# A change to a kernel

A Trainium2 kernel in Tile for eight cores. Each change is traced through the code before it is run; then its result is given, and at the end why.

## The inputs

From the reference program:

~~~python
kernel_name = 'mk_metaformer_d1_conv_nchw384_0df0a3'
~~~

The reference program's inputs, by name, type and shape, before any split over the cores:

~~~text
x: bfloat16 [8, 384, 32, 32]
L0_conv_qkv_w: bfloat16 [384, 1152]
L0_conv_qkv_b: bfloat16 [1152]
L0_conv_proj_w: bfloat16 [384, 384]
L0_conv_proj_b: bfloat16 [384]
L0_conv_mlp_w1: bfloat16 [2, 192]
L0_conv_mlp_b1: bfloat16 [192]
L0_conv_mlp_w2: bfloat16 [192, 8]
L0_conv_mlp_b2: bfloat16 [8]
L0_ffn_W1: bfloat16 [1536, 384]
L0_ffn_b1: bfloat16 [1536]
L0_ffn_W2: bfloat16 [384, 1536]
L0_ffn_b2: bfloat16 [384]
~~~

## The kernel

This version passes the check below. Lines that stand in the diff are not repeated here, as marked.

~~~python
from contextlib import ExitStack
import ml_dtypes
import numpy as np
import concourse.bass as bass
from concourse import mybir
from concourse.libnrt import PhysicalAddress, get_dma_mask_from_physical, logical_to_physical_core_id
F = mybir.dt.float32
B = mybir.dt.bfloat16
ACT = mybir.ActivationFunctionType
ALU = mybir.AluOpType
AX = mybir.AxisListType
ET = mybir.EngineType
LIM = 127.99999
SC = 48.0 ** -0.5
def input_shard_spec():
    return {"x": (("core_a", "core_b", "hbm"), None, None, None)}
def fl(ap):
# ... lines 18 to 24 stand in the diff
    x = ins["x"]
    qkv_w, qkv_b = ins["L0_conv_qkv_w"], ins["L0_conv_qkv_b"]
    proj_w, proj_b = ins["L0_conv_proj_w"], ins["L0_conv_proj_b"]
    mw1, mb1, mw2 = ins["L0_conv_mlp_w1"], ins["L0_conv_mlp_b1"], ins["L0_conv_mlp_w2"]
    W1, b1, W2, b2 = ins["L0_ffn_W1"], ins["L0_ffn_b1"], ins["L0_ffn_W2"], ins["L0_ffn_b2"]
    egrid = nc.dram_tensor("egrid", [8, 4032], B)
# ... lines 31 to 170 stand in the diff
                in_=proj_w[:, :].rearrange("(j e d) n -> e d j n", e=2, d=48)[hh])
        gm = c.tile([128, 2], F, name="gm")
# ... lines 173 to 232 stand in the diff
        ous = {}
        def norm_a(j, n, pv):
            ou = w.tile([128, 512], B, name="ou", tag="ou")
            nc.vector.tensor_copy(ou[:], pv[:])
            ous[j, n] = ou
        def norm_b(j, n):
            ou = ous[j, n]
            lp = psM.tile([128, 512], F, name="lp", tag="mi")
            for q in range(4):
                nc.tensor.matmul(lp[:, 2 * q:2 * q + 2], lhsT=ou[:, q * 128:(q + 1) * 128], rhs=sel[:],
# ... lines 243 to 264 stand in the diff
            nc.vector.tensor_reduce(nm2[:, 0:5], ps[:, 0:380].rearrange("p (g f) -> p g f", g=5), AX.X, ALU.add)
        def bin_scale(nm, cnt):
            nc.vector.tensor_scalar(nm[:], nm[:], 1.0 / cnt, None, op0=ALU.mult)
        def bin_apply(wt, g, gs, nm):
# ... lines 269 to 276 stand in the diff
            ps = psM.tile([128, 512], F, name="psp", tag="mi")
            sl = slice(n * 512, (n + 1) * 512)
            for j in range(4):
                nc.tensor.matmul(ps[:], lhsT=wp[:, j, m * 128:(m + 1) * 128], rhs=oT[j][:, sl],
                                 start=(j == 0), stop=(j == 3))
# ... lines 282 to 374 stand in the diff
            mx1 = c.tile([128, 1], F, name="mx1" + tag)
            nc.vector.tensor_reduce(mx1[:], mx[:], AX.X, ALU.max)
            tp = psM.tile([128, 512], F, name="tpg", tag="mi")
            nc.tensor.transpose(tp[0:1, 0:128], mx1[:], idf[:])
            g = c.tile([1, 4], F, name="g" + tag)
            nc.vector.tensor_reduce(g[:, 0:1], tp[0:1, 0:128], AX.X, ALU.max)
            nc.vector.tensor_scalar(g[:, 1:2], g[:, 0:1], 1e-5, 1.0 / 128.0, op0=ALU.add, op1=ALU.mult)
            nc.vector.reciprocal(g[:, 2:3], g[:, 1:2])
            gb = psM.tile([128, 512], F, name="gb", tag="mi")
            nc.tensor.matmul(gb[:, 0:1], lhsT=onesf[0:1, :], rhs=g[:, 2:3], start=True, stop=True)
            s = c.tile([128, 1], F, name="s" + tag)
            if mult is None:
                nc.vector.tensor_copy(s[:], gb[:, 0:1])
            else:
                nc.vector.tensor_tensor(s[:], gb[:, 0:1], mult[:], op=ALU.mult)
            return s
        y = lt.tile([128, 12, 1024], B, name="y")
        mx = c.tile([128, 24], F, name="mx")
# ... lines 393 to 399 stand in the diff
                                     start=(k == 0), stop=(k == 2))
# ... lines 401 to 410 stand in the diff
            for o in range(3):
                for n in range(2):
                    nc.tensor.matmul(accs(o, n), lhsT=w2t[:, m, o * 128:(o + 1) * 128], rhs=y[:, m, n * 512:(n + 1) * 512],
                                     start=(m == 0), stop=(m == 11))
        z = lt.tile([128, 3, 1024], F, name="z")
        mz = c.tile([128, 6], F, name="mz")
        for o in range(3):
            for n in range(2):
                sl = slice(n * 512, (n + 1) * 512)
                nc.scalar.activation(z[:, o, sl], accs(o, n), ACT.Identity, bias=b2f[:, o:o + 1])
                nc.vector.tensor_reduce(mz[:, 2 * o + n:2 * o + n + 1], z[:, o, sl], AX.X, ALU.max, apply_absolute_value=True)
        s2 = gscale(mz, msk, "2")
        ob = [c.tile([128, 1024], B, name=f"ob{o}") for o in range(3)]
        for o in range(3):
            nc.vector.tensor_scalar(z[:, o], z[:, o], s2[:, 0:1], LIM, op0=ALU.mult, op1=ALU.min)
            nc.vector.scalar_tensor_tensor(ob[o][:], in0=z[:, o], scalar=-LIM, in1=t[:, o], op0=ALU.max, op1=ALU.add)
        ev = [lt.tile([128, 8, 1024], B, name=f"ev{o}") for o in range(3)]
        with tc.collective(replica_groups=[list(range(8))], shared_outs=[e[:] for e in ev], sems=3) as cc:
            for arm in tc.SwitchCoreId([ET.Pool], n=512):
                r = arm.logical % 8
                dst = logical_to_physical_core_id(arm.logical - r, arm.node_id_4, trn_type="TRN2")
                pa = PhysicalAddress.from_phys(dst)
                mask = get_dma_mask_from_physical(arm.pa.phys, dst)
                total = 0
                for q in range(8):
                    pq = logical_to_physical_core_id(arm.logical - r + q, arm.node_id_4, trn_type="TRN2")
                    total += bin(get_dma_mask_from_physical(pq, dst)).count("1")
                for o in range(3):
                    cc.remote_dma(ev[o][:, r], ob[o][:], remote_sem=cc.sems[o], pid=pa.pnc, routing_id=pa.rid,
                                  dma_engine_mask=mask)
                if r == 0:
                    for o in range(3):
                        cc.wait_inc(cc.sems[o], total, acquire=[ev[o][:]])
        for k in tc.Switch({ET.SP: pid}, 8):
            if k == 0:
                for o in range(3):
                    for r in range(0, 8, 4):
                        nc.sync.dma_start(out=outs[0][r:r + 4, o * 128:(o + 1) * 128].rearrange("r p h w -> p r (h w)"),
                                          in_=ev[o][:, r:r + 4])
~~~

## The check

Each version is built for the chip and then run in the instruction-level simulator with its race detector on. The run must end, and the outputs must be finite and agree with the reference within bounds. A version can fail by a data race, a semaphore race, a deadlock, NaN or inf, wrong values, a read of memory that it has not written, or a refusal by the build. The simulator fills memory that was never written with NaN and refuses most reads of bytes that still belong to an earlier tile. Tile gives a tile its slot at its first write; tiles of one tag take their slots in the order in which the code first writes them, while other ready work may be reordered; a deadlock over slots is found when the kernel is built. The race detector takes semaphore waits and drains, with what follows from them, as order. Queue order serves between TensorE's matmuls and transposes, except in the row-tile case below; on another engine it does not order a compute instruction's write after an earlier compute instruction's read, whatever the distance. It also counts as data races, when nothing orders them, two engines on one PSUM bank and 32-partition quadrant, reads included; two matmuls from different row tiles of one tiling mode into one bank and quadrant; and two Pool instructions in which different Q7 cores both read or both write the same 16 partitions, the cores being counted from each operand's start partition. A wait on an engine's compute instruction covers its earlier compute instructions. Most reads of SBUF or PSUM bytes last written under another tensor's name are refused, padding included.

## Change 1, to the kernel above

~~~diff
--- before.py
+++ after.py
@@ -18,7 +18,7 @@
     return ap.rearrange("p a b -> p (a b)")
 def _consts():
     u, cc = np.meshgrid(31.0 - np.arange(63), 31.0 - np.arange(64), indexing="ij")
-    rel = np.stack([u.reshape(-1), cc.reshape(-1)]).astype(ml_dtypes.bfloat16)
+    rel = np.stack([u.reshape(-1), cc.reshape(-1), np.full(4032, 31.0)]).astype(ml_dtypes.bfloat16)
     return rel
 def kernel(tc, ins, outs):
     nc = tc.nc
@@ -31,140 +31,213 @@
     pidm = nc.inline_tensor(np.array([[1.0]] * 5 + [[0.0]] * 3, dtype=np.float32), "ffnmask")
     reld = nc.inline_tensor(_consts(), "reltab")
     idd = nc.inline_tensor(np.eye(128, dtype=np.float32), "ident")
+    idbd = nc.inline_tensor(np.eye(128).astype(ml_dtypes.bfloat16), "identb")
     pid = nc.sync.partition_id()
     with tc.sbuf_pool(name="c", bufs=1) as c, tc.sbuf_pool(name="w", bufs=2) as w, \
-            tc.psum_pool(name="s", bufs=2) as psS, tc.psum_pool(name="pv", bufs=2) as psV, \
-            tc.psum_pool(name="mi", bufs=2) as psM, ExitStack() as st:
+            tc.psum_pool(name="s", bufs=3) as psS, tc.psum_pool(name="pv", bufs=1) as psV, \
+            tc.psum_pool(name="mi", bufs=1) as psM, ExitStack() as st:
         early = st.enter_context(ExitStack())
         ep = early.enter_context(tc.sbuf_pool(name="early", bufs=1))
-        rel = ep.tile([2, 4032], B, name="rel")
-        nc.sync.dma_start(out=rel[:], in_=reld[:, :])
-        w1s = c.tile([2, 192], B, name="w1s")
-        nc.scalar.dma_start(out=w1s[:], in_=mw1[:, :])
-        mbb = c.tile([128, 2], B, name="mbb")
-        nc.scalar.dma_start(out=mbb[:, 0:1], in_=mb1[0:128].unsqueeze(1))
-        for e in range(2):
-            nc.scalar.dma_start(out=mbb[64 * e:64 * e + 64, 1:2], in_=mb1[128:192].unsqueeze(1))
+        ms = st.enter_context(tc.manual_schedule(
+            engines={ET.PE, ET.Activation, ET.DVE, ET.Pool, ET.SP}))
+        rel = ep.tile([3, 4032], B, name="rel")
+        nc.scalar.dma_start(out=rel[:], in_=reld[:, :])
+        w1s = c.tile([3, 192], B, name="w1s")
+        nc.scalar.dma_start(out=w1s[0:2], in_=mw1[:, :])
+        nc.scalar.dma_start(out=w1s[2:3], in_=mb1[:].unsqueeze(0))
+        nc.scalar.preload_act_table_set("gelu_and_others")
         xt = c.tile([128, 3, 1024], B, name="xt")
         xv = x[0].rearrange("(k p) h w -> p k (h w)", p=128)
         for n in range(2):
             nc.sync.dma_start(out=xt[:, :, n * 512:(n + 1) * 512], in_=xv[:, :, n * 512:(n + 1) * 512])
-        idf = c.tile([128, 128], F, name="idf")
-        nc.scalar.dma_start(out=idf[:], in_=idd[:, :])
-        wraw = c.tile([128, 3, 1152], B, name="wraw")
-        wqv = qkv_w[:, :].rearrange("(k p) n -> p k n", p=128)
-        nc.sync.dma_start(out=wraw[:], in_=wqv)
+        idb = c.tile([128, 128], B, name="idb")
+        nc.sync.dma_start(out=idb[:], in_=idbd[:, :])
         w2b = c.tile([128, 3, 8], B, name="w2b")
         nc.vector.memset(w2b[:], 0.0)
-        nc.scalar.dma_start(out=w2b[:, 0], in_=mw2[0:128, :])
-        nc.scalar.dma_start(out=w2b[0:64, 1], in_=mw2[128:192, :])
-        nc.scalar.dma_start(out=w2b[64:128, 2], in_=mw2[128:192, :])
-        bqb = c.tile([128, 4], B, name="bqb")
+        wraw = c.tile([128, 3, 1152], B, name="wraw")
+        nc.sync.dma_start(out=wraw[:], in_=qkv_w[:, :].rearrange("(k p) n -> p k n", p=128))
+        nc.sync.dma_start(out=w2b[:, 0], in_=mw2[0:128, :])
+        nc.sync.dma_start(out=w2b[0:64, 1], in_=mw2[128:192, :])
+        nc.sync.dma_start(out=w2b[64:128, 2], in_=mw2[128:192, :])
+        bqb = c.tile([128, 8], B, name="bqb")
         nc.vector.memset(bqb[:], 0.0)
         for hh in range(2):
-            nc.scalar.dma_start(
-                out=bqb[hh * 64:hh * 64 + 48, :],
+            nc.sync.dma_start(
+                out=bqb[hh * 64:hh * 64 + 48, 0:4],
                 in_=qkv_b[0:384].rearrange("(j e d) -> e d j", e=2, d=48)[hh])
-        bv = c.tile([1, 384], B, name="bv")
-        nc.scalar.dma_start(out=bv[:], in_=qkv_b[768:1152].unsqueeze(0))
-        small = c.tile([128, 18], B, name="small")
-        nc.scalar.dma_start(out=small[:, 0:3], in_=proj_b[:].rearrange("(k p) -> p k", p=128))
-        nc.scalar.dma_start(out=small[:, 3:6], in_=b2[:].rearrange("(k p) -> p k", p=128))
-        nc.scalar.dma_start(out=small[:, 6:18], in_=b1[:].rearrange("(k p) -> p k", p=128))
-        msk = c.tile([128, 1], F, name="msk")
-        nc.sync.dma_start(out=msk[:], in_=pidm[bass.ds(pid, 1), :].broadcast_to([128, 1]))
+        idf = c.tile([128, 128], F, name="idf")
+        nc.sync.dma_start(out=idf[:], in_=idd[:, :])
         w1t = c.tile([128, 3, 1536], B, name="w1t")
         nc.sync.dma_start_transpose(out=w1t[:], in_=W1[:, :])
         w2t = c.tile([128, 12, 384], B, name="w2t")
         nc.sync.dma_start_transpose(out=w2t[:], in_=W2[:, :])
+        for hh in range(2):
+            nc.sync.dma_start(
+                out=bqb[hh * 64:hh * 64 + 48, 4:8],
+                in_=qkv_b[768:1152].rearrange("(j e d) -> e d j", e=2, d=48)[hh])
+        small = c.tile([128, 18], B, name="small")
+        nc.sync.dma_start(out=small[:, 0:3], in_=proj_b[:].rearrange("(k p) -> p k", p=128))
+        nc.sync.dma_start(out=small[:, 3:6], in_=b2[:].rearrange("(k p) -> p k", p=128))
+        nc.sync.dma_start(out=small[:, 6:18], in_=b1[:].rearrange("(k p) -> p k", p=128))
+        msk = c.tile([128, 1], F, name="msk")
+        nc.sync.dma_start(out=msk[:], in_=pidm[bass.ds(pid, 1), :].broadcast_to([128, 1]))
         ones = c.tile([128, 128], B, name="ones")
         nc.vector.memset(ones[:], 1.0)
         onesf = c.tile([1, 128], F, name="onesf")
         nc.vector.memset(onesf[:], 1.0)
-        mbf = c.tile([128, 2], F, name="mbf")
-        nc.vector.tensor_copy(mbf[:], mbb[:])
+        mhalf = c.tile([128, 4], F, name="mhalf")
+        nc.vector.memset(mhalf[:], -0.5)
+        w2f = c.tile([128, 3, 32], F, name="w2f")
+        nc.vector.memset(w2f[:], 0.0)
+        qT = [c.tile([128, 1024], B, name=f"qT{j}") for j in range(4)]
+        kT = [c.tile([128, 1024], B, name=f"kT{j}") for j in range(4)]
+        vs = [c.tile([128, 8, 2, 64], B, name=f"vs{j}") for j in range(4)]
+        wqk = [c.tile([128, 3, 2, 2, 64], B, name=f"wqk{j}") for j in range(4)]
+        for j in range(4):
+            nc.vector.memset(wqk[j][:, :, :, :, 48:64], 0.0)
+            nc.vector.memset(vs[j][:, :, :, 48:64], 1.0)
+        wp = c.tile([128, 4, 384], B, name="wp")
+        nc.gpsimd.memset(wp[:], 0.0)
+        xn = c.tile([128, 3, 1024], B, name="xn", tag="xn")
         hidA = ep.tile([128, 4, 1008], F, name="hidA")
         hidB = ep.tile([128, 2, 1008], F, name="hidB")
-        for n in range(4):
+        def relmm(i):
             ps = psS.tile([128, 2, 512], F, name="ps", tag="s")
             for m in range(2):
-                nc.tensor.matmul(ps[:, m, 0:504], lhsT=w1s[:, 0:128],
-                                 rhs=rel[:, n * 1008 + m * 504:n * 1008 + m * 504 + 504], start=True, stop=True)
-            nc.scalar.activation(hidA[:, n].rearrange("p (m f) -> p m f", m=2),
-                                 ps[:, :, 0:504], ACT.Gelu, bias=mbf[:, 0:1], scale=1.0 / 31.0)
-        for n in range(2):
-            ps = psS.tile([128, 2, 512], F, name="ps", tag="s")
+                if i < 4:
+                    nc.tensor.matmul(ps[:, m, 0:504], lhsT=w1s[:, 0:128],
+                                     rhs=rel[:, i * 1008 + m * 504:i * 1008 + m * 504 + 504], start=True, stop=True)
+                else:
+                    for e in range(2):
+                        o = (2 * e + i - 4) * 1008 + m * 504
+                        nc.tensor.matmul(ps[64 * e:64 * e + 64, m, 0:504], lhsT=w1s[:, 128:192],
+                                         rhs=rel[:, o:o + 504], start=True, stop=True, skip_group_check=True)
+            dst = hidA[:, i] if i < 4 else hidB[:, i - 4]
+            nc.scalar.activation(dst.rearrange("p (m f) -> p m f", m=2), ps[:, :, 0:504], ACT.Gelu, scale=1.0 / 31.0)
+        gp = []
+        def gridmm(kc):
+            if not gp:
+                gp.append(psV.tile([128, 512], F, name="gp0", tag="pv"))
+                gp.append(psM.tile([128, 512], F, name="gp1", tag="mi"))
             for m in range(2):
-                for e in range(2):
-                    o = (2 * e + n) * 1008 + m * 504
-                    nc.tensor.matmul(ps[64 * e:64 * e + 64, m, 0:504], lhsT=w1s[:, 128:192],
-                                     rhs=rel[:, o:o + 504], start=True, stop=True, skip_group_check=True)
-            nc.scalar.activation(hidB[:, n].rearrange("p (m f) -> p m f", m=2),
-                                 ps[:, :, 0:504], ACT.Gelu, bias=mbf[:, 1:2], scale=1.0 / 31.0)
-        w2f = c.tile([128, 3, 32], F, name="w2f")
-        nc.vector.memset(w2f[:], 0.0)
-        nc.vector.tensor_copy(w2f[:, :, 0:8], w2b[:])
-        gp = [psV.tile([128, 512], F, name=f"gp{m}", tag="pv") for m in range(2)]
-        for m in range(2):
-            for kc in range(2):
                 for q in range(4):
                     hid = hidA[:, q] if kc == 0 else hidB[:, q % 2]
                     nc.tensor.matmul(gp[m][32 * q:32 * q + 32, 0:504], lhsT=w2f[:, 0 if kc == 0 else 1 + q // 2],
                                      rhs=hid[:, m * 504:m * 504 + 504],
                                      start=(kc == 0), stop=(kc == 1), skip_group_check=True)
-        nc.scalar.preload_act_table_set("natural_log_exp_and_others")
-        def ln_stats(src, n, eps, sq, tag):
-            sl = slice(n * 512, (n + 1) * 512)
-            mps = psM.tile([128, 512], F, name="mps", tag="mi")
-            vps = psM.tile([128, 512], F, name="vps", tag="mi")
-            for k in range(3):
-                nc.tensor.matmul(mps[:], lhsT=ones[:], rhs=src[:, k, sl], start=(k == 0), stop=(k == 2))
-            for k in range(3):
-                nc.tensor.matmul(vps[:], lhsT=ones[:], rhs=sq[:, k], start=(k == 0), stop=(k == 2))
-            mean = w.tile([128, 512], F, name="mean", tag="mean")
-            nc.vector.tensor_scalar(mean[:], mps[:], 1.0 / 384.0, None, op0=ALU.mult)
-            m2 = w.tile([128, 512], F, name="m2", tag="m2")
-            nc.vector.tensor_tensor(m2[:], mean[:], mean[:], op=ALU.mult)
-            var = w.tile([128, 512], F, name="var", tag="var")
-            nc.vector.scalar_tensor_tensor(var[:], in0=vps[:], scalar=1.0 / 384.0, in1=m2[:],
-                                           op0=ALU.mult, op1=ALU.subtract)
-            nc.vector.tensor_scalar(var[:], var[:], 0.0, eps, op0=ALU.max, op1=ALU.add)
-            nc.scalar.activation(var[:], var[:], ACT.Ln)
-            rs = w.tile([128, 512], B, name="rs", tag="rs")
-            nc.scalar.activation(rs[:], var[:], ACT.Exp, scale=-0.5)
-            return mean, rs
-        def ln_apply(src, dst, n, mean, rs):
-            sl = slice(n * 512, (n + 1) * 512)
-            d = w.tile([128, 3, 512], B, name="d", tag="d")
-            nc.vector.tensor_tensor(d[:], src[:, :, sl], mean[:].unsqueeze(1).broadcast_to([128, 3, 512]), op=ALU.subtract)
-            nc.vector.tensor_tensor(dst[:, :, sl], d[:], rs[:].unsqueeze(1).broadcast_to([128, 3, 512]), op=ALU.mult)
-        xn = c.tile([128, 3, 1024], B, name="xn", tag="xn")
-        sts = []
-        for n in range(2):
+        def ln_sq(src, n):
             sq = w.tile([128, 3, 512], B, name="sq", tag="sq")
             sl = slice(n * 512, (n + 1) * 512)
-            (nc.vector if n == 0 else nc.gpsimd).tensor_tensor(sq[:], xt[:, :, sl], xt[:, :, sl], op=ALU.mult)
-            sts.append(ln_stats(xt, n, 1e-6, sq, str(n)))
-        for n in range(2):
-            ln_apply(xt, xn, n, *sts[n])
-        wqk = [c.tile([128, 3, 2, 2, 64], B, name=f"wqk{j}") for j in range(4)]
-        for j in range(4):
-            nc.gpsimd.memset(wqk[j][:], 0.0)
+            nc.vector.tensor_tensor(sq[:], src[:, :, sl], src[:, :, sl], op=ALU.mult)
+            return sq
+        def ln_sum(src, n, sq, pool, tag):
+            ps = pool.tile([128, 512], F, name="lns", tag=tag)
+            for i in range(4):
+                for k in range(3):
+                    o = n * 512 + i * 128
+                    nc.tensor.matmul(ps[:, i:i + 1], lhsT=src[:, k, o:o + 128], rhs=ones[:, 0:1],
+                                     start=(k == 0), stop=(k == 2), skip_group_check=True)
+            for i in range(4):
+                for k in range(3):
+                    nc.tensor.matmul(ps[:, 4 + i:5 + i], lhsT=sq[:, k, i * 128:(i + 1) * 128], rhs=ones[:, 0:1],
+                                     start=(k == 0), stop=(k == 2), skip_group_check=True)
+            return ps
+        def ln_small(ps, eps):
+            s8 = w.tile([128, 8], F, name="s8", tag="s8")
+            nc.vector.tensor_scalar(s8[:], ps[:, 0:8], 1.0 / 384.0, None, op0=ALU.mult)
+            hl = w.tile([128, 12], B, name="hl", tag="hl")
+            nc.vector.tensor_copy(hl[:, 0:4], s8[:, 0:4])
+            nc.vector.tensor_tensor(hl[:, 4:8], s8[:, 0:4], hl[:, 0:4], op=ALU.subtract)
+            m2 = w.tile([128, 4], F, name="m2", tag="m2")
+            nc.vector.tensor_tensor(m2[:], s8[:, 0:4], s8[:, 0:4], op=ALU.mult)
+            var = w.tile([128, 4], F, name="var", tag="var")
+            nc.vector.tensor_tensor(var[:], s8[:, 4:8], m2[:], op=ALU.subtract)
+            nc.vector.tensor_scalar(var[:], var[:], 0.0, eps, op0=ALU.max, op1=ALU.add)
+            nc.gpsimd.tensor_tensor(hl[:, 8:12], var[:], mhalf[:], op=ALU.pow)
+            return hl
+        def bcol(ap):
+            return ap.broadcast_to([128, 128])
+        def ln_bm(hl, mb):
+            for i in range(4):
+                o = mb[:, i * 128:(i + 1) * 128]
+                nc.tensor.matmul(o, lhsT=bcol(hl[:, i:i + 1]), rhs=idb[:], start=True, stop=False, skip_group_check=True)
+                nc.tensor.matmul(o, lhsT=bcol(hl[:, 4 + i:5 + i]), rhs=idb[:], start=False, stop=True, skip_group_check=True)
+        def ln_br(hl, rb):
+            for i in range(4):
+                nc.tensor.matmul(rb[:, i * 128:(i + 1) * 128], lhsT=bcol(hl[:, 8 + i:9 + i]), rhs=idb[:],
+                                 start=True, stop=True, skip_group_check=True)
+        def ln_d(src, n, mb):
+            d = w.tile([128, 3, 512], B, name="d", tag="d")
+            nc.vector.tensor_tensor(d[:], src[:, :, n * 512:(n + 1) * 512], mb.unsqueeze(1).broadcast_to([128, 3, 512]),
+                                    op=ALU.subtract)
+            return d
+        def ln_r(rb, act):
+            rs = w.tile([128, 512], B, name="rs", tag="rs")
+            if act:
+                nc.scalar.activation(rs[:], rb, ACT.Copy)
+            else:
+                nc.vector.tensor_copy(rs[:], rb)
+            return rs
+        def ln_m(dst, n, d, rs):
+            nc.vector.tensor_tensor(dst[:, :, n * 512:(n + 1) * 512], d[:], rs[:].unsqueeze(1).broadcast_to([128, 3, 512]),
+                                    op=ALU.mult)
+        def wpad(j):
             for t in range(2):
                 nc.gpsimd.tensor_copy(wqk[j][:, :, t, :, 0:48],
                                       wraw[:, :, t * 384 + j * 96:t * 384 + j * 96 + 96].rearrange("p k (e d) -> p k e d", e=2))
+        def rev(n):
+            hi = 1023 - n * 512
+            lo = hi - 512
+            return slice(hi, lo if lo >= 0 else None, -1)
+        def qk_mm(j, t, n, ps):
+            for k in range(3):
+                nc.tensor.matmul(ps, lhsT=fl(wqk[j][:, k, t]), rhs=xn[:, k, n * 512:(n + 1) * 512],
+                                 start=(k == 0), stop=(k == 2))
+        warm = c.tile([128, 512], B, name="warm")
+        nc.vector.memset(warm[:], 1.0)
+        wps = psM.tile([128, 512], F, name="wps", tag="mi")
+        for i in range(6):
+            nc.tensor.matmul(wps[:], lhsT=ones[:], rhs=warm[:], start=True, stop=True)
         bqf = c.tile([128, 4], F, name="bqf")
-        nc.vector.tensor_copy(bqf[:], bqb[:])
+        relmm(0)
+        relmm(1)
+        relmm(2)
+        sq0 = ln_sq(xt, 0)
+        st0 = ln_sum(xt, 0, sq0, psM, "mi")
+        sq1 = ln_sq(xt, 1)
+        hl0 = ln_small(st0, 1e-6)
+        relmm(3)
+        st1 = ln_sum(xt, 1, sq1, psV, "pv")
+        relmm(4)
+        relmm(5)
+        mb0 = psS.tile([128, 2, 512], F, name="mb0", tag="s")
+        ln_bm(hl0, mb0[:, 0])
+        d0 = ln_d(xt, 0, mb0[:, 0])
+        ln_br(hl0, mb0[:, 1])
+        rs0 = ln_r(mb0[:, 1], False)
+        ln_m(xn, 0, d0, rs0)
+        wpad(0)
+        hl1 = ln_small(st1, 1e-6)
+        nc.vector.tensor_copy(bqf[:], bqb[:, 0:4])
+        nc.scalar.preload_act_table_set("natural_log_exp_and_others")
+        kq0 = psS.tile([128, 2, 512], F, name="kq0", tag="s")
+        qk_mm(0, 1, 0, kq0[:, 0])
+        nc.scalar.activation(kT[0][:, 0:512], kq0[:, 0], ACT.Copy)
+        qk_mm(0, 0, 0, kq0[:, 1])
+        nc.scalar.activation(qT[0][:, rev(0)], kq0[:, 1], ACT.Identity, bias=bqf[:, 0:1])
+        nc.vector.tensor_copy(w2f[:, :, 0:8], w2b[:])
+        mb1 = psS.tile([128, 2, 512], F, name="mb1", tag="s")
+        ln_bm(hl1, mb1[:, 0])
+        d1 = ln_d(xt, 1, mb1[:, 0])
+        ln_br(hl1, mb1[:, 1])
+        rs1 = ln_r(mb1[:, 1], False)
+        ln_m(xn, 1, d1, rs1)
+        gridmm(0)
+        gridmm(1)
+        for j in range(1, 4):
+            wpad(j)
         smf = c.tile([128, 18], F, name="smf")
-        nc.vector.tensor_copy(smf[:], small[:])
         pbf, b2f, b1f = smf[:, 0:3], smf[:, 3:6], smf[:, 6:18]
-        idb = c.tile([128, 128], B, name="idb")
-        nc.vector.tensor_copy(idb[:], idf[:])
-        sel = c.tile([128, 2], B, name="sel")
-        nc.vector.tensor_copy(sel[:, 0:1], idf[:, 48:49])
-        nc.vector.tensor_copy(sel[:, 1:2], idf[:, 112:113])
-        wp = c.tile([128, 4, 384], B, name="wp")
-        nc.gpsimd.memset(wp[:], 0.0)
         for hh in range(2):
             nc.sync.dma_start(
                 out=wp[hh * 64:hh * 64 + 48],
@@ -173,60 +246,53 @@
         for m in range(2):
             nc.vector.tensor_reduce(gm[:, m:m + 1], gp[m][:, 0:504], AX.X, ALU.max)
         nc.vector.tensor_tensor(gm[:, 0:1], gm[:, 0:1], gm[:, 1:2], op=ALU.max)
-        tp = psM.tile([128, 512], F, name="tp", tag="mi")
-        nc.tensor.transpose(tp[0:1, 0:128], gm[:, 0:1], idf[:])
-        gr = c.tile([1, 32], F, name="gr")
-        nc.vector.tensor_reduce(gr[:], tp[0:1, 0:128].rearrange("p (q h) -> p h q", q=4), AX.X, ALU.max)
-        gr4 = c.tile([1, 4, 32], F, name="gr4")
-        nc.vector.tensor_copy(gr4[:], gr[:].unsqueeze(1).broadcast_to([1, 4, 32]))
-        tp2 = psM.tile([128, 512], F, name="tp2", tag="mi")
-        nc.tensor.matmul(tp2[:, 0:1], lhsT=fl(gr4[:]), rhs=onesf[0:1, 0:1], start=True, stop=True)
-        nbias = c.tile([128, 1], F, name="nbias")
-        nc.vector.tensor_scalar(nbias[:], tp2[:, 0:1], -1.0, 66.0, op0=ALU.mult, op1=ALU.add)
-        eg = c.tile([128, 2, 504], B, name="eg")
-        for m in range(2):
-            nc.scalar.activation(eg[:, m], gp[m][:, 0:504], ACT.Exp, bias=nbias[:, 0:1])
-        for q in range(4):
-            nc.sync.dma_start(out=egrid[:, q * 1008:(q + 1) * 1008], in_=fl(eg[32 * q:32 * q + 8]))
         early.close()
         att = st.enter_context(ExitStack())
         ptp = att.enter_context(tc.sbuf_pool(name="pt", bufs=20, reuse_waits="tile"))
         ea = att.enter_context(tc.sbuf_pool(name="ea", bufs=1, reuse_waits="tile"))
         E = [ea.tile([128, 2, 60, 32], B, name=f"E{j}") for j in range(4)]
-        for h in range(8):
-            for a in range(4):
-                nc.sync.dma_start(out=E[h // 2][32 * a:32 * a + 32, h % 2],
-                                  in_=bass.AP(tensor=egrid, offset=h * 4032 + a * 64, ap=[[1, 32], [64, 60], [1, 32]]))
-        qT = [ea.tile([128, 1024], B, name=f"qT{j}") for j in range(4)]
-        kT = [ea.tile([128, 1024], B, name=f"kT{j}") for j in range(4)]
-        vs = [ea.tile([128, 8, 2, 64], B, name=f"vs{j}") for j in range(4)]
-        for j in range(4):
-            nc.gpsimd.memset(vs[j][:], 1.0)
-        def rev(n):
-            hi = 1023 - n * 512
-            lo = hi - 512
-            return slice(hi, lo if lo >= 0 else None, -1)
+        gr = c.tile([1, 32], F, name="gr")
+        gr4 = c.tile([1, 4, 32], F, name="gr4")
+        nbias = c.tile([128, 1], F, name="nbias")
+        eg = c.tile([128, 2, 504], B, name="eg")
+        def gmax():
+            tp = psS.tile([128, 2, 512], F, name="tp", tag="s")
+            nc.tensor.transpose(tp[0:1, 0, 0:128], gm[:, 0:1], idf[:])
+            nc.vector.tensor_reduce(gr[:], tp[0:1, 0, 0:128].rearrange("p (q h) -> p h q", q=4), AX.X, ALU.max)
+            nc.vector.tensor_copy(gr4[:], gr[:].unsqueeze(1).broadcast_to([1, 4, 32]))
+            nc.tensor.matmul(tp[:, 1, 0:1], lhsT=fl(gr4[:]), rhs=onesf[0:1, 0:1], start=True, stop=True)
+            nc.vector.tensor_scalar(nbias[:], tp[:, 1, 0:1], -1.0, 66.0, op0=ALU.mult, op1=ALU.add)
+        def egrid_exp():
+            for m in range(2):
+                nc.scalar.activation(eg[:, m], gp[m][:, 0:504], ACT.Exp, bias=nbias[:, 0:1])
+            for q in range(4):
+                nc.sync.dma_start(out=egrid[:, q * 1008:(q + 1) * 1008], in_=fl(eg[32 * q:32 * q + 8]))
+            for h in range(8):
+                for a in range(4):
+                    nc.sync.dma_start(out=E[h // 2][32 * a:32 * a + 32, h % 2],
+                                      in_=bass.AP(tensor=egrid, offset=h * 4032 + a * 64, ap=[[1, 32], [64, 60], [1, 32]]))
+        def kq1():
+            ps = psS.tile([128, 2, 512], F, name="kq1", tag="s")
+            qk_mm(0, 1, 1, ps[:, 0])
+            nc.vector.tensor_copy(kT[0][:, 512:1024], ps[:, 0])
+            qk_mm(0, 0, 1, ps[:, 1])
+            nc.vector.tensor_scalar(qT[0][:, rev(1)], ps[:, 1], bqf[:, 0:1], None, op0=ALU.add)
         def q_proj(j, n):
             ps = psM.tile([128, 512], F, name="psq", tag="mi")
-            for k in range(3):
-                nc.tensor.matmul(ps[:], lhsT=fl(wqk[j][:, k, 0]), rhs=xn[:, k, n * 512:(n + 1) * 512],
-                                 start=(k == 0), stop=(k == 2))
+            qk_mm(j, 0, n, ps[:])
             nc.vector.tensor_scalar(qT[j][:, rev(n)], ps[:], bqf[:, j:j + 1], None, op0=ALU.add)
         def k_proj(j, n):
             ps = psM.tile([128, 512], F, name="psk", tag="mi")
-            for k in range(3):
-                nc.tensor.matmul(ps[:], lhsT=fl(wqk[j][:, k, 1]), rhs=xn[:, k, n * 512:(n + 1) * 512],
-                                 start=(k == 0), stop=(k == 2))
+            qk_mm(j, 1, n, ps[:])
             nc.vector.tensor_copy(kT[j][:, n * 512:(n + 1) * 512], ps[:])
         def v_proj(j, n):
             ps = psM.tile([128, 512], F, name="psv", tag="mi")
             for i in range(4):
                 kt = 4 * n + i
-                o = ps[:, i * 96:(i + 1) * 96]
                 for k in range(3):
-                    nc.tensor.matmul(o, lhsT=xn[:, k, kt * 128:(kt + 1) * 128], rhs=wraw[:, k, 768 + j * 96:864 + j * 96],
-                                     start=(k == 0), stop=False)
-                nc.tensor.matmul(o, lhsT=ones[0:1, :], rhs=bv[:, j * 96:(j + 1) * 96], start=False, stop=True)
+                    nc.tensor.matmul(ps[:, i * 96:(i + 1) * 96], lhsT=xn[:, k, kt * 128:(kt + 1) * 128],
+                                     rhs=wraw[:, k, 768 + j * 96:864 + j * 96], start=(k == 0), stop=(k == 2),
+                                     skip_group_check=True)
             nc.vector.tensor_copy(vs[j][:, 4 * n:4 * n + 4, :, 0:48],
                                   ps[:, 0:384].rearrange("p (t e d) -> p t e d", t=4, e=2))
         oT = [c.tile([128, 1024], B, name=f"oT{j}") for j in range(4)]
@@ -243,22 +309,26 @@
                                  start=True, stop=True, skip_group_check=True)
             lr = w.tile([128, 8], F, name="lr", tag="lr")
             nc.vector.reciprocal(lr[:], lp[:, 0:8])
-            lb = w.tile([128, 4, 2, 64], B, name="lb", tag="lb")
-            nc.vector.tensor_copy(lb[:], lr[:].rearrange("p (q e) -> p q e", e=2).unsqueeze(3).broadcast_to([128, 4, 2, 64]))
+            lb = w.tile([128, 8], B, name="lb", tag="lb")
+            nc.vector.tensor_copy(lb[:], lr[:])
             ous[j, n] = (ou, lb)
         def norm_c(j, n):
             ou, lb = ous.pop((j, n))
             rb = psM.tile([128, 512], F, name="rb", tag="mi")
             for q in range(4):
-                nc.tensor.matmul(rb[:, q * 128:(q + 1) * 128], lhsT=fl(lb[:, q]), rhs=idb[:],
-                                 start=True, stop=True, skip_group_check=True)
+                for hh in range(2):
+                    nc.tensor.matmul(rb[64 * hh:64 * hh + 64, q * 128:(q + 1) * 128],
+                                     lhsT=lb[:, 2 * q + hh:2 * q + hh + 1].broadcast_to([128, 64]), rhs=idb[:],
+                                     start=True, stop=True, skip_group_check=True)
             nc.vector.tensor_tensor(oT[j][:, rev(1 - n)], rb[:], ou[:], op=ALU.mult)
-        def bin_mean1(g, nm1):
+        nm1 = c.tile([128, 5], F, name="nm1")
+        nm2 = c.tile([128, 5], F, name="nm2")
+        def bin_mean1(g):
             ps = psM.tile([128, 512], F, name="psb", tag="mi")
             for k in range(3):
                 nc.tensor.matmul(ps[:, 0:307], lhsT=ones[:], rhs=w1t[:, k, g * 307:(g + 1) * 307], start=(k == 0), stop=(k == 2))
             nc.vector.tensor_reduce(nm1[:, g:g + 1], ps[:, 0:307], AX.X, ALU.add)
-        def bin_mean2(nm2):
+        def bin_mean2():
             ps = psM.tile([128, 512], F, name="psb", tag="mi")
             for k in range(12):
                 nc.tensor.matmul(ps[:, 0:380], lhsT=ones[:], rhs=w2t[:, k, 0:380], start=(k == 0), stop=(k == 11))
@@ -269,8 +339,14 @@
             v = wt[:, :, g * gs:(g + 1) * gs]
             nc.vector.tensor_scalar(v, v, nm[:, g:g + 1], 1e30, op0=ALU.subtract, op1=ALU.mult)
             nc.vector.tensor_scalar(v, v, 1.0, -1.0, op0=ALU.min, op1=ALU.max)
-        nm1 = c.tile([128, 5], F, name="nm1")
-        nm2 = c.tile([128, 5], F, name="nm2")
+        def vbias():
+            ps = psM.tile([128, 512], F, name="psvb", tag="mi")
+            for m in range(3):
+                for j in range(4):
+                    nc.tensor.matmul(ps[:, m:m + 1], lhsT=wp[:, j, m * 128:(m + 1) * 128], rhs=bqb[:, 4 + j:5 + j],
+                                     start=(j == 0), stop=(j == 3), skip_group_check=True)
+            nc.vector.tensor_copy(smf[:], small[:])
+            nc.vector.tensor_tensor(pbf, pbf, ps[:, 0:3], op=ALU.add)
         t = c.tile([128, 3, 1024], B, name="t")
         tn = c.tile([128, 3, 1024], B, name="tn", tag="xn")
         def proj(n, m):
@@ -282,93 +358,117 @@
             nc.vector.scalar_tensor_tensor(t[:, m, sl], in0=ps[:], scalar=pbf[:, m:m + 1], in1=xt[:, m, sl],
                                            op0=ALU.add, op1=ALU.add)
         l2 = {}
-        def ln2_sq(n):
-            sq = w.tile([128, 3, 512], B, name="sq", tag="sq")
-            sl = slice(n * 512, (n + 1) * 512)
-            nc.vector.tensor_tensor(sq[:], t[:, :, sl], t[:, :, sl], op=ALU.mult)
-            l2[n] = sq
-        def ln2_stats(n):
-            l2[n] = ln_stats(t, n, 1e-5, l2[n], "t")
-        def ln2_apply(n):
-            ln_apply(t, tn, n, *l2[n])
+        def ln2_a(n):
+            sq = ln_sq(t, n)
+            st_ = ln_sum(t, n, sq, psM, "mi")
+            l2[n] = ln_small(st_, 1e-5)
+        def ln2_b(n):
+            mb = psM.tile([128, 512], F, name="mb2", tag="mi")
+            ln_bm(l2[n], mb[:])
+            d = ln_d(t, n, mb[:])
+            rb = psV.tile([128, 512], F, name="rb2", tag="pv")
+            ln_br(l2[n], rb[:])
+            rs = ln_r(rb[:], True)
+            ln_m(tn, n, d, rs)
         units = [(j, n, kt) for j in range(4) for n in range(2) for kt in range(8)]
         N = len(units)
+        C = N // 2
         fill = {}
         def at(step, f, *a):
             fill.setdefault(step, []).append((f, a))
+        at(0, kq1)
+        at(1, egrid_exp)
+        at(1, v_proj, 0, 0)
+        at(2, v_proj, 0, 1)
         for j in range(1, 4):
-            b0 = 16 * (j - 1)
-            for i, (f, n) in enumerate(((q_proj, 0), (k_proj, 0), (k_proj, 1), (q_proj, 1), (v_proj, 0), (v_proj, 1))):
-                at(b0 + (5 if j == 1 else 3) + 2 * i, f, j, n)
+            b0 = 8 * (j - 1)
+            for i, (f, n) in enumerate(((q_proj, 0), (k_proj, 0), (k_proj, 1), (v_proj, 0), (v_proj, 1), (q_proj, 1))):
+                at(b0 + (2 if j == 1 else 1) + i, f, j, n)
         for g in range(5):
-            at(17 + 2 * g, bin_mean1, g, nm1)
-        at(27, bin_scale, nm1, 307.0 * 384.0)
-        at(28, bin_mean2, nm2)
-        at(29, bin_scale, nm2, 76.0 * 1536.0)
+            at(4 + g, bin_mean1, g)
+        at(9, bin_scale, nm1, 307.0 * 384.0)
+        at(9, bin_mean2)
+        at(10, bin_scale, nm2, 76.0 * 1536.0)
+        at(11, vbias)
         for g in range(5):
-            at(34 + 2 * g, bin_apply, w1t, g, 307, nm1)
-            at(35 + 2 * g, bin_apply, w2t, g, 76, nm2)
-        with tc.manual_schedule(engines={ET.PE, ET.Activation, ET.DVE, ET.Pool}):
-            nc.vector.memset(w1t[:, :, 1535:1536], 0.0)
-            nc.vector.memset(w2t[:, :, 380:384], 0.0)
-            k_proj(0, 0)
-            q_proj(0, 0)
-            k_proj(0, 1)
-            q_proj(0, 1)
-            v_proj(0, 0)
-            v_proj(0, 1)
-            stile, ptile, pvt = {}, {}, {}
-            def qk(i):
-                j, n, kt = units[i]
-                s = psS.tile([128, 2, 512], F, name="s", tag="s")
-                qo = 512 * (1 - n)
-                for hh in range(2):
-                    r = slice(64 * hh, 64 * hh + 64)
-                    nc.tensor.matmul(s[:, hh], lhsT=kT[j][r, kt * 128:(kt + 1) * 128], rhs=qT[j][r, qo:qo + 512],
-                                     start=True, stop=True)
-                stile[i] = s
-            def soft(i):
-                j, n, kt = units[i]
-                p = ptp.tile([128, 2, 512], B, name="p")
-                nc.scalar.activation(p[:], stile.pop(i)[:], ACT.Exp, scale=SC)
-                ro = 4 * kt + 16 * (1 - n)
-                ew = E[j][:, :, ro:ro + 16].rearrange("p e a b -> p e (a b)")
-                (nc.gpsimd if i % 4 == 1 else nc.vector).tensor_tensor(p[:], p[:], ew, op=ALU.mult)
-                ptile[i] = p
-            def pvm(i):
-                j, n, kt = units[i]
-                if kt == 0:
-                    pvt[j, n] = psV.tile([128, 512], F, name="pv", tag="pv")
-                pv = pvt[j, n]
-                p = ptile.pop(i)
-                for hh in range(2):
-                    nc.tensor.matmul(pv[64 * hh:64 * hh + 64, :], lhsT=vs[j][:, kt, hh], rhs=p[:, hh],
-                                     start=(kt == 0), stop=(kt == 7), skip_group_check=True)
-            LAG = 6
-            qk(0)
-            for i in range(N + LAG + 8):
-                if i + 1 < N:
-                    qk(i + 1)
-                if i < N:
-                    soft(i)
-                if LAG <= i < N + LAG:
-                    pvm(i - LAG)
-                    j, n, kt = units[i - LAG]
+            at(12 + 2 * g, bin_apply, w1t, g, 307, nm1)
+            at(13 + 2 * g, bin_apply, w2t, g, 76, nm2)
+        stile, ptile, pvt = {}, {}, {}
+        def qk(i):
+            j, n, kt = units[i]
+            s = psS.tile([128, 2, 512], F, name="s", tag="s")
+            qo = 512 * (1 - n)
+            for hh in range(2):
+                r = slice(64 * hh, 64 * hh + 64)
+                nc.tensor.matmul(s[:, hh], lhsT=kT[j][r, kt * 128:(kt + 1) * 128], rhs=qT[j][r, qo:qo + 512],
+                                 start=True, stop=True)
+            stile[i] = s
+        def soft(i):
+            p = ptp.tile([128, 2, 512], B, name="p")
+            nc.scalar.activation(p[:], stile.pop(i)[:], ACT.Exp, scale=SC)
+            ptile[i] = p
+        def mult(i):
+            j, n, kt = units[i]
+            p = ptile[i]
+            ro = 4 * kt + 16 * (1 - n)
+            ew = E[j][:, :, ro:ro + 16].rearrange("p e a b -> p e (a b)")
+            (nc.gpsimd if i % 4 == 1 else nc.vector).tensor_tensor(p[:], p[:], ew, op=ALU.mult)
+        def pvm(i):
+            j, n, kt = units[i]
+            if kt == 0:
+                pvt[j, n] = psV.tile([128, 512], F, name="pv", tag="pv")
+            pv = pvt[j, n]
+            p = ptile.pop(i)
+            for hh in range(2):
+                nc.tensor.matmul(pv[64 * hh:64 * hh + 64, :], lhsT=vs[j][:, kt, hh], rhs=p[:, hh],
+                                 start=(kt == 0), stop=(kt == 7), skip_group_check=True)
+        LAG0 = 6
+        qk(0)
+        qk(1)
+        gmax()
+        nc.vector.memset(w1t[:, :, 1535:1536], 0.0)
+        nc.vector.memset(w2t[:, :, 380:384], 0.0)
+        sel = c.tile([128, 2], B, name="sel")
+        nc.vector.tensor_copy(sel[:, 0:1], idf[:, 48:49])
+        nc.vector.tensor_copy(sel[:, 1:2], idf[:, 112:113])
+        emitted = 0
+        cy = 0
+        while cy < C or emitted < N or fill:
+            if cy < C:
+                soft(2 * cy)
+                soft(2 * cy + 1)
+            fs = fill.pop(cy, [])
+            if cy == 0:
+                for f, a in fs:
+                    f(*a)
+                fs = []
+            if cy + 1 < C:
+                qk(2 * cy + 2)
+                qk(2 * cy + 3)
+            if cy % 2 == 1 and cy >= LAG0 - 1 and emitted < N:
+                nb = 2 if emitted + 8 <= 2 * cy - 2 else 1
+                if cy >= C:
+                    nb = 1
+                for _ in range(nb):
+                    for i in range(emitted, emitted + 4):
+                        pvm(i)
+                    emitted += 4
+                    j, n, kt = units[emitted - 1]
                     if kt == 7:
                         norm_a(j, n, pvt.pop((j, n)))
-                        at(i + 1, norm_b, j, n)
-                        at(i + 2, norm_c, j, n)
+                        at(cy + 1, norm_b, j, n)
+                        at(cy + 2, norm_c, j, n)
                         if j == 3:
                             for m in range(3):
-                                at(i + 3 + m, proj, n, m)
-                            at(i + 5, ln2_sq, n)
-                            at(i + 6, ln2_stats, n)
-                            at(i + 7, ln2_apply, n)
-                for f, a in fill.pop(i, []):
-                    f(*a)
-            for i in sorted(fill):
-                for f, a in fill[i]:
-                    f(*a)
+                                at(cy + 3, proj, n, m)
+                            at(cy + 4, ln2_a, n)
+                            at(cy + 5, ln2_b, n)
+            for f, a in fs:
+                f(*a)
+            if cy < C:
+                mult(2 * cy)
+                mult(2 * cy + 1)
+            cy += 1
         att.close()
         lt = st.enter_context(tc.sbuf_pool(name="late", bufs=1, reuse_waits="tile"))
         def gscale(mx, mult, tag):
@@ -393,7 +493,7 @@
         for n in range(2):
             sl = slice(n * 512, (n + 1) * 512)
             for m in range(12):
-                pool, tag = ((psS, "s"), (psV, "pv"), (psM, "mi"))[m % 3]
+                pool, tag = ((psS, "s"), (psS, "s"), (psS, "s"), (psV, "pv"), (psM, "mi"))[m % 5]
                 ps = pool.tile([128, 512], F, name="psf", tag=tag)
                 for k in range(3):
                     nc.tensor.matmul(ps[:], lhsT=w1t[:, k, m * 128:(m + 1) * 128], rhs=tn[:, k, sl],
@@ -401,10 +501,9 @@
                 nc.scalar.activation(y[:, m, sl], ps[:], ACT.Identity, bias=b1f[:, m:m + 1])
                 nc.vector.tensor_reduce(mx[:, 12 * n + m:12 * n + m + 1], y[:, m, sl], AX.X, ALU.max, apply_absolute_value=True)
         s1 = gscale(mx, None, "1")
-        acc = [psS.tile([128, 2, 512], F, name="acc0", tag="s"), psS.tile([128, 2, 512], F, name="acc1", tag="s")]
-        av = [psV.tile([128, 512], F, name="av0", tag="pv"), psV.tile([128, 512], F, name="av1", tag="pv")]
+        acc = [psS.tile([128, 2, 512], F, name=f"acc{o}", tag="s") for o in range(3)]
         def accs(o, n):
-            return acc[o][:, n] if o < 2 else av[n][:]
+            return acc[o][:, n]
         for m in range(12):
             nc.scalar.activation(y[:, m], y[:, m], ACT.Gelu, scale=s1[:, 0:1])
             nc.vector.tensor_scalar(y[:, m], y[:, m], LIM, None, op0=ALU.min)
~~~

### Trace

1. Hunks in order.
- `_consts`: a third row of 31.0, so `rel` is [3, 4032] and the MLP bias goes through `w1s[2:3]`.
- Setup: PSUM pools become s=3, pv=1, mi=1. `manual_schedule` now covers PE, ACT, DVE, Pool and SP from the start. DMAs are reordered. `qT`, `kT`, `vs` and `wqk` sit in pool `c`.
- Layer norm: statistics become columns, `pow` runs on Pool, and a matmul against `idb` broadcasts them.
- Grid: `gp0` is in tag pv and `gp1` in tag mi. The max moves into `gmax`, and Exp plus the `egrid` and `E` DMAs move into `egrid_exp`.
- Norm: `lb` shrinks to [128, 8]. `vbias` is new, and `ln2_a`/`ln2_b` replace three calls.
- Loop: cycles of two units, `mult` is split from `soft`, and fill steps are renumbered.
- FFN: `psf` pool choice is out of five, and `acc` takes three s tiles.

2. PSUM space. Tag s has 3 slots of [128, 2, 512] fp32, 2 banks each, so 6 banks. pv takes 1 and mi takes 1, which makes 8 of 8. It fits exactly.

3. SBUF space. Pool `c` comes to about 98.8 KB (`w1t` and `w2t` 18432, `qT` and `kT` 16384, `vs` 8192, `oT` 8192, `wraw` 6912, `xt`, `xn`, `t`, `ob`, `wqk` 6144 each, and the rest). Pool `w` is about 16.8 KB. The late pool is 24576 + 12288 + 49152 = 86016. The total is about 201.6 KB of the about 212,800 usable bytes, over 5 KiB below the limit.

4. Bias through the matmul. The contraction is w·u + w·c + 31·b, and the Gelu has `scale=1.0 / 31.0`, giving b exactly once. `w1s` rows 0:2 and 2:3 are both loaded under that name. This agrees with the old formula.

5. Does the early part block on one-slot tags? For mi: `wps`, then `st0`, then `gp1`. `ln_small(st0)` precedes `gridmm`. For pv: `st1`, then `gp0`. `hl1 = ln_small(st1, 1e-6)` precedes `gridmm(0)`. For s: `ps` of `relmm`, then `mb0`, `kq0`, `mb1`, each with readers issued before its slot comes round. No cycle is visible.

6. Operand rules in the new layer norm. `nc.gpsimd.tensor_tensor(hl[:, 8:12], var[:], mhalf[:], op=ALU.pow)` has SBUF operands only, which suits Pool because the Trainium skill says GpSimd cannot access PSUM. `ln_d` has one PSUM input, `mb`, and one SBUF input, and so does `norm_c`. Each group in `ln_sum` finishes its accumulation before the next one in that bank begins, so clearing the bits of the bank harms no open sum.

7. The `gp` tiles are held until `egrid_exp`. Who needs mi or pv first? `gmax` uses psS, as does `kq1`. At cycle 1 `egrid_exp` precedes `v_proj(0, 0)` in `fs`, so `gp1` is read before `psv` is first written. The first `pv` tile comes at cycle 5. No blockage there.

8. Emission by hand, with C = 32 and N = 64.
- Cycle 5: `emitted + 8 <= 2 * cy - 2` is 8 <= 8, so nb = 2 and emitted = 8.
- Cycle 7: 16 <= 12 is false, so emitted = 12. From there four units go out per odd cycle: cycle 9 gives 16, cycle 29 gives 56, cycle 31 gives 60, cycle 33 gives 64.
- The question is whether `rb2` in pv, at cycle 34 for n = 0, meets an open `pv`. Unit (3,1) opens its `pv` at cycle 31 and `norm_a` reads it at cycle 33, one cycle before. It does not. For n = 1, `ln2_b` is at cycle 38, after every `pv`.

9. Cycle 0 by hand.
- `soft(0)` and `soft(1)` write `p` tiles from `stile`.
- `fs = fill.pop(0, [])` holds only `kq1`, from `at(0, kq1)`. It runs, then `fs = []`.
- `qk(2)` and `qk(3)` are issued. `cy % 2 == 1` is false, so no `pvm`.
- Then `if cy < C:` gives `mult(0)` and `mult(1)`.

10. What does `mult(0)` read? Unit 0 is (0, 0, 0), so `ro = 4 * 0 + 16 * 1 = 16` and `ew = E[0][:, :, 16:32]`, on DVE. `mult(1)` has `ro = 20` and reads `E[0][:, :, 20:36]` on Pool.

11. Who writes `E[0]` under that name before that? The only writer printed is the DMA `out=E[h // 2][32 * a:32 * a + 32, h % 2]` inside `egrid_exp`. The old code issued these DMAs ahead of the loop, and the diff removes that block. The sole call is `at(1, egrid_exp)`, run in the fill of cycle 1. The declaration `E = [ea.tile(...)]` writes nothing.

12. Could reordering or tracking rescue it? Dependencies come from program order, and the code issues `mult(0)` and `mult(1)` before the DMA. The DMA would be ordered after the read as a write after read, never before it. Engine order is also fixed under `manual_schedule`. So the two reads precede any write of `E[0]`, and the tile has not even been given a slot, since that comes at the first write.

13. A middle trip for contrast: at cycle 1 the fill runs before `mult(2)` and `mult(3)`, so those follow the DMAs. Only the two units of cycle 0 are affected, yet they are read on every schedule.

14. Remaining places. In the FFN, `acc` takes three two-bank s slots after the `psf` readers. `gscale` uses mi for `tpg`, and `gb` comes after the reduce of `tpg`. `tn` under tag xn first writes in `ln2_b`, long after the projections have read `xn`. `vbias` writes `smf` at cycle 11, before `proj` at cycle 32. None of these offers an earlier fault.

15. Weighing. The one certain fault is `mult(0)`/`mult(1)` reading `E[0]` in cycle 0, ahead of its only writes in cycle 1. It is an access to a tile never written, so the expected failure is a refused read of unwritten memory; NaN spreading from it or a builder complaint about it are the less likely labels.

Verdict before the run: it reads memory that it has not written, or goes out of bounds (chance of passing: 4 in 100).

### Result

The version read memory that it had not written, or went out of bounds.

~~~text
concourse.bass_interp.WorkerFailure: Worker process crashed during simulation: 1 (exit code 1), 2 (exit code 1), 3 (exit code 1), 4 (exit code 1), 5 (exit code 1), 6 (exit code 1), 7 (exit code 1), 8 (exit code 1)
Worker 1 raised RuntimeError: Attempt to read data for sbuf tensor E0_391 (id: 60) accessed memory that's uninitialized
(The other workers' errors are in this exception's `raised`, and on stderr.)
~~~

## Trying a fix

Step 11 found this fault: `E0_391` in the message is `E[0]`, read by `mult(0)` and `mult(1)` in cycle 0, while its only writer waits for cycle 1. Cycle 0 runs its fills before `mult`, so `egrid_exp` belongs there, after `kq1`.

~~~diff
--- before.py
+++ after.py
@@ -378,5 +378,5 @@
             fill.setdefault(step, []).append((f, a))
         at(0, kq1)
-        at(1, egrid_exp)
+        at(0, egrid_exp)
         at(1, v_proj, 0, 0)
         at(2, v_proj, 0, 1)
~~~

All 32 `E` loads now precede every `mult`, and `nbias` already comes from `gmax` before the loop. `egrid_exp` takes no PSUM tile and still precedes `psv` in tag mi, and space totals stay the same. `kq1` follows `soft(0)`, so its s slot can be freed. The remaining risk is a second fault hidden in the later layer norm or FFN, since the first run stopped early; a recount shows none. Chance of passing: 80 in 100.

The patched version passed the check.

The run confirms that moving `egrid_exp` to cycle 0 removes the fault and that the check finds no second one behind it; the patched version was not run on a chip. The patch cures the fault. It gives up the grid's two Exp activations following `soft(2)` and `soft(3)` on Activation. Calling `mult(0)` and `mult(1)` after the cycle 1 fills would be another place to mend.

## Why change 1 failed

The rule is that most reads of a tile, these multiplies' among them, must follow a write of it in the code's own order; the check fails a version that makes such a read of memory it has not written. A DMA issued later can only be ordered after the read, so no wait that Tile adds could help. In the earlier kernel the loads of `E` stood ahead of the whole loop, which protected the first multiplies.

On a chip (not run) the first two units would be multiplied by whatever the SBUF bytes held, so the code implies wrong results there too.

The trace in hindsight. The forecast was right, and by the real cause. Steps 9 to 11 decided it, and they hold. Recounts agree: emission 8, 12, 16, then 56, 60, 64 at cycles 29, 31, 33; late pool 86016 bytes; PSUM 8 banks.

Step 12's remark that the tile "has not even been given a slot" did not turn into a refusal by the build: the build accepted the kernel and the simulator met the read. The patched version, alike but for one line, also bears out for the simulator the one-slot pv and mi tags and the Pool `pow`, and shows that the space suffices.

To carry over. When a change moves a tile's only writer from straight-line code into a step-numbered fill table, run the cycles by hand up to the tile's first reader and confirm that the writer has been issued before it, in an earlier cycle or earlier in the same one.
